# Layer 1 linear attention: division of the per-chunk K·V products between GpSimd and VectorE, and timing of the first expert-weight loads

A Trainium2 kernel in raw Bass, reviewed for correctness before it was run.

## The reference

~~~python
import numpy as np
import jax
import jax.numpy as jnp
def _softmax(x, axis=-1):
    return jax.nn.softmax(x, axis=axis)
def _gelu(x):
    return jax.nn.gelu(x, approximate=True)
def _silu(x):
    return jax.nn.silu(x)
def _sigmoid(x):
    return jax.nn.sigmoid(x)
def _layernorm(x, axis=-1, eps=1e-05):
    m = jnp.mean(x, axis=axis, keepdims=True)
    v = jnp.var(x, axis=axis, keepdims=True)
    return (x - m) / jnp.sqrt(v + eps)
def _scatter_add(tgt, idx, src, axis=0):
    return tgt.at[idx].add(src)
def _segment_sum(src, seg, n):
    return jax.ops.segment_sum(src, seg, n)
kernel_name = 'mk_recurrent_d2_jaxref_r8_b607f4'
def setup_inputs(seed: int=0):
    np.random.seed(seed)
    _w = jnp.asarray
    def _L0_attn_setup():
        import jax, jax.numpy as jnp
        import numpy as np
        B, N, D, H = (4, 256, 128, 16)
        HD = D // H
        key = jax.random.key(seed)
        k1, k2, k3 = jax.random.split(key, 3)
        scale = 1.0 / np.sqrt(D)
        return {'x': jax.random.normal(k1, (B, N, D), dtype=jnp.float32), 'w_qkv': jax.random.normal(k2, (D, 3 * D), dtype=jnp.float32) * scale, 'b_qkv': jnp.zeros((3 * D,), dtype=jnp.float32), 'w_proj': jax.random.normal(k3, (D, D), dtype=jnp.float32) * scale, 'b_proj': jnp.zeros((D,), dtype=jnp.float32)}
    _L0_attn_in = _L0_attn_setup()
    def _L0_ffn_setup():
        import jax, jax.numpy as jnp
        import numpy as np
        D = 128
        F = 352
        E = 8
        TOP_K = 2
        key = jax.random.key(seed)
        ks = jax.random.split(key, 6)
        std = 0.02
        x = jax.random.normal(ks[0], (2, 256, D), dtype=jnp.float32)
        router_w = jax.random.normal(ks[1], (D, E), dtype=jnp.float32) * std
        w1 = jax.random.normal(ks[2], (E, D, F), dtype=jnp.float32) * std
        v1 = jax.random.normal(ks[3], (E, D, F), dtype=jnp.float32) * std
        w2 = jax.random.normal(ks[4], (E, F, D), dtype=jnp.float32) * std
        bias = jnp.zeros((D,), dtype=jnp.float32)
        return {'x': x, 'router_w': router_w, 'w1': w1, 'v1': v1, 'w2': w2, 'bias': bias}
    _L0_ffn_in = _L0_ffn_setup()
    def _L1_attn_setup():
        import jax, jax.numpy as jnp
        import numpy as np
        B, L, D, H = (2, 256, 128, 16)
        d = D // H
        key = jax.random.key(seed)
        ks = jax.random.split(key, 6)
        X = jax.random.normal(ks[0], (B, L, D), dtype=jnp.float32)
        scale = 0.02
        Wq = scale * jax.random.normal(ks[1], (D, D), dtype=jnp.float32)
        Wk = scale * jax.random.normal(ks[2], (D, D), dtype=jnp.float32)
        Wv = scale * jax.random.normal(ks[3], (D, D), dtype=jnp.float32)
        Wc = scale * jax.random.normal(ks[4], (D, D), dtype=jnp.float32)
        Ltri = scale * jax.random.normal(ks[5], (H, d, d), dtype=jnp.float32)
        return {'X': X, 'Wq': Wq, 'Wk': Wk, 'Wv': Wv, 'Wc': Wc, 'Ltri': Ltri}
    _L1_attn_in = _L1_attn_setup()
    def _L1_ffn_setup():
        import jax, jax.numpy as jnp
        import numpy as np
        E, K = (8, 2)
        B, S, H, F = (2, 256, 128, 512)
        EPS = 1e-12
        def _expert_ffn(xf, Wi_e, bi_e, Wg_e, bg_e, Wo_e, bo_e, g_e, b_e):
            h = jax.nn.gelu(xf @ Wi_e + bi_e, approximate=False) * jax.nn.sigmoid(xf @ Wg_e + bg_e)
            r = xf + (h @ Wo_e + bo_e)
            mu = jnp.mean(r, axis=-1, keepdims=True)
            var = jnp.mean(jnp.square(r - mu), axis=-1, keepdims=True)
            return (r - mu) * jax.lax.rsqrt(var + EPS) * g_e + b_e
        key = jax.random.key(seed)
        ks = jax.random.split(key, 8)
        s = 0.02
        return {'x': jax.random.normal(ks[0], (B, S, H), jnp.float32), 'Wr': jax.random.normal(ks[1], (H, E), jnp.float32) * s, 'br': jnp.zeros((E,), jnp.float32), 'Wi': jax.random.normal(ks[2], (E, H, F), jnp.float32) * s, 'bi': jnp.zeros((E, F), jnp.float32), 'Wg': jax.random.normal(ks[3], (E, H, F), jnp.float32) * s, 'bg': jnp.zeros((E, F), jnp.float32), 'Wo': jax.random.normal(ks[4], (E, F, H), jnp.float32) * s, 'bo': jnp.zeros((E, H), jnp.float32), 'gamma': jnp.ones((E, H), jnp.float32), 'beta': jnp.zeros((E, H), jnp.float32)}
    _L1_ffn_in = _L1_ffn_setup()
    _d = {'L0_attn_x': _L0_attn_in['x'], 'L0_attn_w_qkv': _L0_attn_in['w_qkv'], 'L0_attn_b_qkv': _L0_attn_in['b_qkv'], 'L0_attn_w_proj': _L0_attn_in['w_proj'], 'L0_attn_b_proj': _L0_attn_in['b_proj'], 'L0_ffn_router_w': _L0_ffn_in['router_w'], 'L0_ffn_w1': _L0_ffn_in['w1'], 'L0_ffn_v1': _L0_ffn_in['v1'], 'L0_ffn_w2': _L0_ffn_in['w2'], 'L0_ffn_bias': _L0_ffn_in['bias'], 'L1_attn_Wq': _L1_attn_in['Wq'], 'L1_attn_Wk': _L1_attn_in['Wk'], 'L1_attn_Wv': _L1_attn_in['Wv'], 'L1_attn_Wc': _L1_attn_in['Wc'], 'L1_attn_Ltri': _L1_attn_in['Ltri'], 'L1_ffn_Wr': _L1_ffn_in['Wr'], 'L1_ffn_br': _L1_ffn_in['br'], 'L1_ffn_Wi': _L1_ffn_in['Wi'], 'L1_ffn_bi': _L1_ffn_in['bi'], 'L1_ffn_Wg': _L1_ffn_in['Wg'], 'L1_ffn_bg': _L1_ffn_in['bg'], 'L1_ffn_Wo': _L1_ffn_in['Wo'], 'L1_ffn_bo': _L1_ffn_in['bo'], 'L1_ffn_gamma': _L1_ffn_in['gamma'], 'L1_ffn_beta': _L1_ffn_in['beta']}
    _x0 = _d['L0_attn_x']
    _d['L0_attn_x'] = jax.random.normal(jax.random.fold_in(jax.random.key(seed), 1), (8, 512, 128), dtype=_x0.dtype)
    del _x0
    return _d
def reference(L0_attn_x, L0_attn_w_qkv, L0_attn_b_qkv, L0_attn_w_proj, L0_attn_b_proj, L0_ffn_router_w, L0_ffn_w1, L0_ffn_v1, L0_ffn_w2, L0_ffn_bias, L1_attn_Wq, L1_attn_Wk, L1_attn_Wv, L1_attn_Wc, L1_attn_Ltri, L1_ffn_Wr, L1_ffn_br, L1_ffn_Wi, L1_ffn_bi, L1_ffn_Wg, L1_ffn_bg, L1_ffn_Wo, L1_ffn_bo, L1_ffn_gamma, L1_ffn_beta):
    def _L0_attn_ref(x, w_qkv, b_qkv, w_proj, b_proj):
        import jax, jax.numpy as jnp
        import numpy as np
        B, N, D, H = (4, 256, 128, 16)
        HD = D // H
        b, n, c = x.shape
        h, hd = (H, HD)
        qkv = x @ w_qkv + b_qkv
        qkv = qkv.reshape(b, n, 3, h, hd)
        q = jnp.transpose(qkv[:, :, 0], (0, 2, 1, 3))
        k = jnp.transpose(qkv[:, :, 1], (0, 2, 1, 3))
        v = jnp.transpose(qkv[:, :, 2], (0, 2, 1, 3))
        attn = jnp.einsum('bhqd,bhkd->bhqk', q, k) * hd ** (-0.5)
        attn = jax.nn.softmax(attn, axis=-1)
        out = jnp.einsum('bhqk,bhkd->bhqd', attn, v)
        out = jnp.transpose(out, (0, 2, 1, 3)).reshape(b, n, c)
        return out @ w_proj + b_proj
    def _L0_ffn_ref(x, router_w, w1, v1, w2, bias):
        import jax, jax.numpy as jnp
        import numpy as np
        D = 128
        F = 352
        E = 8
        TOP_K = 2
        B, S, d = x.shape
        xt = x.reshape(B * S, d)
        scores = jax.nn.softmax(xt @ router_w, axis=-1)
        expert_weights, expert_idx = jax.lax.top_k(scores, TOP_K)
        h = jax.nn.gelu(jnp.einsum('td,edf->tef', xt, w1), approximate=False) * jnp.einsum('td,edf->tef', xt, v1)
        y = jnp.einsum('tef,efd->ted', h, w2)
        yk = jnp.take_along_axis(y, expert_idx[:, :, None], axis=1)
        out = jnp.sum(expert_weights[:, :, None] * yk, axis=1) + bias
        return out.reshape(B, S, d)
    def _L1_attn_ref(X, Wq, Wk, Wv, Wc, Ltri):
        import jax, jax.numpy as jnp
        import numpy as np
        B, L, D, H = (2, 256, 128, 16)
        d = D // H
        Bsz, Lq, Dm = X.shape
        Q = (X @ Wq.T).reshape(Bsz, Lq, H, d)
        K = (X @ Wk.T).reshape(Bsz, Lq, H, d)
        V = (X @ Wv.T).reshape(Bsz, Lq, H, d)
        KV = jnp.einsum('blhd,blhe->blhde', K, V)
        KVc = jnp.cumsum(KV, axis=1)
        Y = jnp.einsum('blhd,blhde->blhe', Q, KVc)
        mask = jnp.tril(jnp.ones((1, d, d), dtype=X.dtype))
        Lm = Ltri * mask
        Bm = Lm @ jnp.swapaxes(Lm, -2, -1)
        Y = jnp.einsum('hed,blhd->blhe', Bm, Y)
        Y = Y.reshape(Bsz, Lq, Dm)
        return Y @ Wc.T
    def _L1_ffn_ref(x, Wr, br, Wi, bi, Wg, bg, Wo, bo, gamma, beta):
        import jax, jax.numpy as jnp
        import numpy as np
        E, K = (8, 2)
        B, S, H, F = (2, 256, 128, 512)
        EPS = 1e-12
        def _expert_ffn(xf, Wi_e, bi_e, Wg_e, bg_e, Wo_e, bo_e, g_e, b_e):
            h = jax.nn.gelu(xf @ Wi_e + bi_e, approximate=False) * jax.nn.sigmoid(xf @ Wg_e + bg_e)
            r = xf + (h @ Wo_e + bo_e)
            mu = jnp.mean(r, axis=-1, keepdims=True)
            var = jnp.mean(jnp.square(r - mu), axis=-1, keepdims=True)
            return (r - mu) * jax.lax.rsqrt(var + EPS) * g_e + b_e
        b, s, h = x.shape
        T = b * s
        xf = x.reshape(T, h)
        probs = jax.nn.softmax(xf @ Wr + br, axis=-1)
        topw, topi = jax.lax.top_k(probs, K)
        topw = topw / jnp.sum(topw, axis=-1, keepdims=True)
        c = jnp.zeros((T, E), x.dtype).at[jnp.arange(T)[:, None], topi].set(topw)
        y = jax.vmap(_expert_ffn, in_axes=(None, 0, 0, 0, 0, 0, 0, 0, 0))(xf, Wi, bi, Wg, bg, Wo, bo, gamma, beta)
        out = jnp.einsum('te,eth->th', c, y)
        return out.reshape(b, s, h)
    x = L0_attn_x
    xn = _layernorm(x, axis=-1)
    s = _L0_attn_ref(xn, L0_attn_w_qkv, L0_attn_b_qkv, L0_attn_w_proj, L0_attn_b_proj)
    g = _silu(_L0_ffn_ref(xn, L0_ffn_router_w, L0_ffn_w1, L0_ffn_v1, L0_ffn_w2, L0_ffn_bias))
    x = x + s * g
    xn = _layernorm(x, axis=-1)
    s = _L1_attn_ref(xn, L1_attn_Wq, L1_attn_Wk, L1_attn_Wv, L1_attn_Wc, L1_attn_Ltri)
    g = _silu(_L1_ffn_ref(xn, L1_ffn_Wr, L1_ffn_br, L1_ffn_Wi, L1_ffn_bi, L1_ffn_Wg, L1_ffn_bg, L1_ffn_Wo, L1_ffn_bo, L1_ffn_gamma, L1_ffn_beta))
    x = x + s * g
    return x
_drawn_inputs = setup_inputs
def setup_inputs(seed=0):
    import zlib
    import numpy as np
    out = dict(_drawn_inputs(seed))
    spreads = {'L0_attn_b_qkv': (0.0, 0.8),
     'L0_attn_b_proj': (0.0, 0.8),
     'L0_ffn_bias': (0.0, 0.8),
     'L1_ffn_br': (0.0, 0.8),
     'L1_ffn_bi': (0.0, 0.8),
     'L1_ffn_bg': (0.0, 0.8),
     'L1_ffn_bo': (0.0, 0.8),
     'L1_ffn_gamma': (1.0, 0.6),
     'L1_ffn_beta': (0.0, 0.8)}
    factors = {'L0_attn_w_qkv': 8.0,
     'L0_attn_w_proj': 7.379,
     'L0_ffn_router_w': 8.0,
     'L0_ffn_w1': 8.0,
     'L0_ffn_v1': 8.0,
     'L0_ffn_w2': 8.0,
     'L1_attn_Wq': 8.0,
     'L1_attn_Wk': 8.0,
     'L1_attn_Wv': 8.0,
     'L1_attn_Wc': 8.0,
     'L1_attn_Ltri': 8.0,
     'L1_ffn_Wr': 8.0,
     'L1_ffn_Wi': 8.0,
     'L1_ffn_Wg': 8.0,
     'L1_ffn_Wo': 8.0}
    for name, (base, spread) in spreads.items():
        noise = np.random.default_rng([zlib.crc32(name.encode()), seed]).standard_normal(out[name].shape)
        drawn = base * np.exp(spread * noise) if base else spread * noise
        out[name] = jnp.asarray(drawn.astype(out[name].dtype))
    for name, factor in factors.items():
        out[name] = (out[name] * factor).astype(out[name].dtype)
    return out
~~~

## The kernel before

This version passed the check below.

Parts that the change does not touch are left out, as marked.

~~~python
from contextlib import ExitStack
import concourse.bass as bass
from concourse import mybir
F32 = mybir.dt.float32
F32R = mybir.dt.float32r
BF16 = mybir.dt.bfloat16
I32 = mybir.dt.int32
U32 = mybir.dt.uint32
ALU = mybir.AluOpType
ACT = mybir.ActivationFunctionType
AX = mybir.AxisListType.X
P = 128
EXPERTS = 8
SEQS = 8
SEQ = 512
QT = SEQ // P
TOK_TILES = SEQS * QT
HEADS = 16
HD = 8
GROUPS = 4
TILE = 512
TILES = 23
CHOICES = 2 * TOK_TILES
EPS_LN = 1e-5
EPS_EXPERT = 1e-12
def build(nc, x, w_qkv, b_qkv, w_proj, b_proj, router_w, w1, v1, w2, ffn_bias,
          Wq, Wk, Wv, Wc, Ltri, Wr, br, Wi, bi, Wg, bg, Wo, bo, gamma, beta, out):
    D = x.shape[2]
    F0 = w1.shape[2]
    F1 = Wi.shape[2]
    SCALE = float(HD) ** -0.5
    CH = [[(0, 128), (128, 128), (256, F0 - 256)], [(c * 128, 128) for c in range(F1 // 128)]]
    DX = D + 2
    slots_x = [nc.dram_tensor(f"slots_x{L}", [TILES * TILE, DX], F32, kind="Internal").ap() for L in range(2)]
    TOKENS, TOKEN_ROW = SEQS * SEQ, TILES * TILE
    token_y = nc.dram_tensor("token_y", [TOKEN_ROW + 2 * TOKENS, D], F32, kind="Internal").ap()
    halves_w = [nc.dram_tensor(f"halves_w{L}", [EXPERTS, P, 2, 2 * (F0, F1)[L]], F32, kind="Internal").ap()
                for L in range(2)]
    q_halves = nc.dram_tensor("q_halves", [SEQS, HEADS, 32, SEQ], F32, kind="Internal").ap()
    k_halves = nc.dram_tensor("k_halves", [SEQS, HEADS, 32, SEQ], F32, kind="Internal").ap()
    ctx = ExitStack()
    with ctx:
        def sb(name, shape, dt=F32):
            return ctx.enter_context(nc.sbuf_tensor(name, shape, dt))
        def sem(name):
            return ctx.enter_context(nc.semaphore(name))
        ps = ctx.enter_context(nc.psum_tensor("ps", [P, 8, 512], F32))
# ... lines 48 to 107 left out
        ntile = sb("ntile", [P, EXPERTS])
        first = sb("first", [P, EXPERTS])
        off = sb("off", [P, EXPERTS])
        posw = sb("posw", [P, CHOICES, EXPERTS])
# ... lines 112 to 130 left out
        def stage():
            space = ExitStack()
            count = [0]
            def take(*shape, dt=F32):
                count[0] += 1
                return space.enter_context(nc.sbuf_tensor(f"stage{len(stages)}_{count[0]}", [P, *shape], dt)
# ... lines 137 to 141 left out
        NZ = TILES * TILE // P
        SLOT_PARTS = [(a, min(a + 12, NZ)) for a in range(0, NZ, 12)]
        N_SLOT = 16 * len(SLOT_PARTS)
        LOADS_AT, LOADS = 12 * SEQ, 8 * F1 + 14 * D + 8 * DX
# ... lines 146 to 244 left out
        xs_in = [sem(f"xs_in{n}") for n in range(4)]
        kv_even_set, kv_odd_set = sem("kv_even_set"), sem("kv_odd_set")
        qkv_mm, qkv_set, qT_mm, qT_set, state_mm, state_set = (
            sem("qkv_mm"), sem("qkv_set"), sem("qT_mm"), sem("qT_set"), sem("state_mm"), sem("state_set"))
# ... lines 249 to 253 left out
        def seq_of(tile, b):
            return tile[:, b, :] if isinstance(b, int) else tile[:, bass.ds(b, 1), :].rearrange("p a n -> p (a n)")
        def rows_of(tile, b):
            return tile[:, b * QT:(b + 1) * QT, :] if isinstance(b, int) else tile[:, bass.ds(b * QT, QT), :]
        def split3(pe, out_ap, w_hi_ap, w_lo_ap, x_hi_ap, x_lo_ap, start=True, stop=True):
            pe.matmul(out_ap, w_hi_ap, x_hi_ap, start=start, stop=False)
            pe.matmul(out_ap, w_hi_ap, x_lo_ap, start=False, stop=False)
            return pe.matmul(out_ap, w_lo_ap, x_hi_ap, start=False, stop=stop)
        def steps(eng, step):
            class Now:
                def __init__(self, u):
# ... lines 265 to 267 left out
                    self.halves = u % GROUPS == 3 and -1 <= u < 25
                    self.first = u < 1
                    self.even, self.tail_even, self.load_even = (n // GROUPS % 2 for n in (u, u - 1, u + 1))
            for u in range(-3, 1):
                step(u, u % GROUPS, u // GROUPS, Now(u))
            for u in range(1, 33):
                step(u, u % GROUPS, u // GROUPS, Now(u))
        def chunk_head(step, first=-4, end=0):
            for m in range(first, end):
                step(m, m, 0, lambda n, m=m: 0 <= m + n < TOK_TILES)
        def chunk_steps(eng, step, first=0):
            for m in range(first, TOK_TILES + 3):
                step(m, m, 0, lambda n, m=m: 0 <= m + n < TOK_TILES)
        def load_output(eng, b, n):
# ... lines 282 to 284 left out
        def turned_bank(L, b):
            return b % 2 if L else (0, 1, 3, 4)[b % 4]
        def outer_product(eng, s):
            four = [P, HEADS, HD, HD]
# ... lines 289 to 295 left out
        def bank_of(i):
            return 1 if i == 15 else i % 3
        def head_rows(tile, g, j):
            return tile[32 * j:32 * j + 32, g, :]
# ... lines 300 to 303 left out
        N_A, N_B = 4, 12
        X_PARTS = ((0, 2), (2, 4), (4, SEQS))
        PIECE = [(L, w, side, e) for L, pair in enumerate(((w1, v1), (Wi, Wg)))
                 for e in range(EXPERTS) for side, w in enumerate(pair)]
        PIECES = len(PIECE) // 2
        NDN = [2, 2]
        block = ctx.enter_context(nc.Block())
        @block.sync
        def _(sp):
# ... lines 313 to 338 left out
            def store_halves(b):
                for o, dst in enumerate((k_halves, q_halves)):
                    sp.wait_ge(lo_set, b * 2 + (o + 1))
                    for n, half_rows in enumerate(((Hi, Lo, Hi), (Hi, Hi, Lo))[o]):
                        rows = (dst[b, :, 8 * n:8 * n + 8, :] if isinstance(b, int) else
                                dst[bass.ds(b, 1), :, 8 * n:8 * n + 8, :].rearrange("a h r n -> (a h) r n"))
                        sp.dma_start(rows, half_rows[:, 1 - o, :].bitcast(F32)).then_inc(halves_out, 16)
            def load_group(u, g, bw):
                if not (isinstance(u, int) and u < 1):
                    sp.wait_ge(st_mm, u * 16)
                elif u >= -1:
                    sp.wait_ge(s_mm, u * 16 + 17)
                sp.wait_ge(halves_out, bw * 96 + 96)
                g3 = (g + 3) % GROUPS
                def rows_of_heads(src, h0, h1, n):
                    rows = src[bw, h0:h1, 0:n, :] if isinstance(bw, int) else \
                        src[bass.ds(bw, 1), h0:h1, 0:n, :].rearrange("a h r n -> (a h) r n")
                    return rows.rearrange("h r n -> (h r) n")
                for j in range(4):
                    sp.dma_start(Ks[32 * j:32 * j + 24, g3, :].bitcast(F32),
                                 rows_of_heads(k_halves, 4 * g3 + j, 4 * g3 + j + 1, 24)).then_inc(group_in[g3 % 2], 16)
                sp.dma_start(Qs[:, g3, :].bitcast(F32),
                             rows_of_heads(q_halves, 4 * g3, 4 * g3 + 4, 32)).then_inc(group_in[g3 % 2], 16)
            def attend(u, g, b, now):
                if now.load:
                    load_group(u, g, b if g == 0 else b + 1)
                if now.low:
                    max_rows(u + 1, (g + 1) % 2, (g + 1) % GROUPS)
                if now.halves:
                    store_halves(b + 2)
            store_halves(0)
            sp.wait_ge(ld_b, 16 * N_B)
            sp.wait_ge(ks_const, GROUPS)
            steps(sp, attend)
            def expert_loads(L, first=False):
                nch = len(CH[L])
                F = (F0, F1)[L]
                down = (w2, Wo)[L]
                def expert_of(i):
                    return sp.value_load(eid[0:1, bass.ds(i, 1)], min_val=0, max_val=EXPERTS - 1)
                def load_up(i, r, e=None):
                    e = expert_of(i) if e is None else e
                    sp.dma_start(wu[:, r, :, 0:2 * F].bitcast(F32),
                                 halves_w[L][bass.ds(e, 1), :, :, :].rearrange("a p h n -> (a p) h n")
                                 ).then_inc(up_in[L][r], 16)
                def load_x(i, r, e=None):
                    sp.dma_start(xg[:, r, :, :].rearrange("p k d -> p (k d)"),
                                 slots_x[L][bass.ds(i * TILE, TILE), :].rearrange("(p k) d -> p (k d)", p=P)
                                 ).then_inc(xg_in[L][r], 16)
                    if L == 1 and e is not None:
                        load_bo(r, e)
                def load_bo(r, e):
                    sp.dma_start(bo_row[:, r, :], bo[bass.ds(e, 1), :].to_broadcast([P, D])).then_inc(xg_in[1][r], 16)
                def load_down(i, r, e=None):
                    e = expert_of(i) if e is None else e
                    wd = down[bass.ds(e, 1), :, :].rearrange("a f n -> (a f) n")
                    if L == 0:
                        sp.dma_start(wdn[:, r, 0:2, :],
                                     wd[0:2 * P, :].rearrange("(c p) n -> p c n", p=P)).then_inc(dn_in[L][r], 16)
                        sp.dma_start(wdn[0:F - 2 * P, r, 2, :], wd[2 * P:F, :]).then_inc(dn_in[L][r], 16)
                    else:
                        sp.dma_start(wdn[:, r, :, :],
                                     wd.rearrange("(c p) n -> p c n", p=P)).then_inc(dn_in[L][r], 16)
                        sp.dma_start(ebcol[:, r, :],
                                     ebias[:, bass.ds(e, 1), :].rearrange("p a n -> p (a n)")).then_inc(dn_in[L][r], 16)
                def load_vecs(i, r, e=None):
                    e = expert_of(i) if e is None else e
                    for n, w in enumerate((gamma, beta)):
                        sp.dma_start(vecs[:, r, n, :],
                                     w[bass.ds(e, 1), :].to_broadcast([P, D])).then_inc(vec_in[r], 16)
                def first_weights():
                    sp.wait_ge(pos_set[L], 2)
                    sp.wait_ge(halves_out, SEQS * 96)
                    for r in range(2):
                        sp.wait_ge(halves_stored[r], 16 * PIECES)
                    for i in range(2):
                        e = expert_of(i)
                        load_up(i, i, e)
                        load_down(i, i, e)
                        if L == 1:
                            load_bo(i, e)
                            load_vecs(i, i, e)
                if first:
                    first_weights()
                    return
                sp.wait_ge(scattered[L], 16 * CHOICES)
                for i in range(2):
                    load_x(i, i)
                def refill(i, r, down=True):
                    e1 = expert_of(i + 1) if down else None
                    e2 = expert_of(i + 2)
                    if down:
                        sp.wait_ge(down_mm[L], i * nch)
                        load_down(i + 1, 1 - r, e1)
                    sp.wait_ge(gT_mm[L], i + 1)
                    sp.wait_ge(ids_set[L], i + 1)
                    if L == 1:
                        sp.wait_ge(xb_set, i + 1)
                    load_x(i + 2, r, e2)
                    sp.wait_ge(up_mm[L], (i + 1) * nch)
                    load_up(i + 2, r, e2)
                    if L == 1 and down:
                        sp.wait_ge(y_set[1], i)
                        load_vecs(i + 1, 1 - r, e1)
                refill(0, 0, down=False)
                refill(1, 1)
                for k in range(1, TILES // 2 - 1):
                    refill(k * 2, 0)
                    refill(k * 2 + 1, 1)
                refill(TILES - 3, 0)
                sp.wait_ge(down_mm[L], (TILES - 2) * nch)
                load_down(TILES - 1, 0)
                if L == 1:
                    sp.wait_ge(y_set[1], TILES - 2)
                    load_vecs(TILES - 1, 0)
            def load_outputs(L):
                for r in range(2):
                    sp.wait_ge(y_stored[L][r], 64 * ((TILES + 1 - r) // 2))
                for b in range(SEQS):
                    if b >= 4:
                        sp.wait_ge(z_ready[L], b - 3)
                    load_output(sp, b, 0)
            def store_out(b):
                sp.wait_ge(x_set[1], b + 1)
                sp.dma_start(out[b, :, :].rearrange("(t p) d -> p t d", p=P),
                             xres[:, QT * b:QT * (b + 1), :]).then_inc(stored, 16)
            expert_loads(0, first=True)
            expert_loads(0)
            load_outputs(0)
            def load_chunk(m, s, k, now):
                if now(4):
                    if now(0):
                        sp.wait_ge(qkv_mm, m + 1)
                    b, c = chunk_of(s + 4, k)
                    for n, src in enumerate((xT_hi, xT_lo)):
                        sp.dma_start(xs[:, s % 4, n, :].bitcast(F32),
                                     seq_of(src, b)[:, c * P:(c + 1) * P].bitcast(F32)).then_inc(xs_in[s % 4], 16)
                if m == 6:
                    expert_loads(1, first=True)
            sp.wait_ge(xlo_set[1], 2)
            chunk_head(load_chunk)
            sp.wait_ge(xlo_set[1], SEQS)
            chunk_steps(sp, load_chunk)
            expert_loads(1)
            load_outputs(1)
            for b in range(SEQS):
                store_out(b)
            sp.wait_ge(stored, 16 * SEQS)
        @block.gpsimd
        def _(pool):
            def fill(ap, value):
                pool.memset(ap, value).then_inc(pool_con, 1)
            fill(ident[:, :], 0.0)
            fill(before[:, :], 1.0)
            fill(ones_b[:, :], 1.0)
            fill(before64[:, :], 1.0)
            fill(ones64[:, :], 1.0)
            fill(causal[:, :], 1.0)
            fill(before8[:, :, :], 1.0)
            fill(half[:, :], -0.5)
            fill(one_row[:, :], 1.0)
            fill(kmask[:, :], 1.0)
            pool.wait_ge(pool_con, 10)
            def keep(ap, pattern, base, mult, op=ALU.is_ge, fill_with=0.0):
                pool.affine_select(out=ap, in_=ap, compare_op=op, fill=fill_with, base=base,
                                   pattern=pattern, channel_multiplier=mult).then_inc(pool_con, 1)
# ... lines 505 to 570 left out
            def load_piece(n):
                L, w, side, e = PIECE[n]
                F = (F0, F1)[L]
# ... lines 574 to 593 left out
            def outer(m):
                pool.wait_ge(qkv_set, m + 1)
                if m >= 4:
                    pool.wait_ge(sum_mm, m - 3)
                outer_product(pool, m).then_inc(kv_odd_set if m % 2 else kv_even_set, 1)
            def token_root(L, b):
                t = slice(b * QT, (b + 1) * QT)
                pool.wait_ge(veps_set[L], b + 1)
                pool.tensor_tensor(rstd[:, t], veps[:, t], half[:, t], ALU.pow).then_inc(rstd_set[L], 1)
            def gated(L, b):
                r = b % 2
                pool.wait_ge(silu_set[L], b + 1)
                pool.tensor_tensor(sg[:, r, :, :], sg[:, r, :, :], rows_of(attn, b), ALU.mult).then_inc(gated_set, 1)
            def norm_and_scatter(L):
                if L == 0:
                    pool.wait_ge(slots_zero, 2 * N_SLOT)
                else:
                    pool.wait_ge(xn_set[1], SEQS)
                    for m in range(4):
                        outer(m)
                for n in range(2):
                    if n == 1:
                        pool.wait_ge(scattered[L], 16 * TOK_TILES)
                    pool.wait_ge(xn_set[L], SEQS)
                    pool.iota(xn[:, :, D:D + 1], [[P, TOK_TILES], [0, 1]], base=TOKEN_ROW + n * TOKENS, channel_multiplier=1,
                              allow_small_or_imprecise_dtypes=True).then_inc(row_set, 1)
                    pool.wait_ge(pos_set[L], 1)
                    pool.tensor_copy(xn[:, :, D + 1:DX], wsel[:, :, n:n + 1]).then_inc(row_set, 1)
                    pool.wait_ge(row_set, 4 * L + 2 * n + 2)
                    for t in range(TOK_TILES):
                        c = 2 * t + n
                        m = (n * TOK_TILES + t) // 4 * 2 + 4
                        if L == 1 and t % 4 == 2 and m < TOK_TILES - 2:
                            outer(m)
                        pool.indirect_dma_start(
                            out=slots_x[L], out_offset=bass.IndirectOffsetOnAxis(ap=pos[:, c:c + 1], axis=0),
                            in_=xn[:, t, :], in_offset=None).then_inc(scattered[L], 16)
                        if L == 0 and t % 2 == 1:
                            piece = n * (TOK_TILES // 2) + t // 2
                            if piece >= 5:
                                pool.wait_ge(onorm_set, piece - 4)
                            split_piece(piece)
            def experts(L):
                def add_bias(i, r, k):
                    pool.wait_ge(xg_in[L][r], (k + 1) * 32)
                    if not (isinstance(i, int) and i < 2):
                        pool.wait_ge(y_read[L], i - 1)
                    pool.tensor_tensor(xb[:, r, :, :], xg[:, r, :, 0:D],
                                       spread(bo_row[:, r, :], 1, [P, 4, D]), ALU.add).then_inc(xb_set, 1)
                def root(i, r):
                    pool.wait_ge(evar_set, i + 1)
                    pool.tensor_tensor(everstd[:, r, :], everstd[:, r, :], half[:, 0:4], ALU.pow
                                       ).then_inc(erstd_set, 1)
                def rows_of_tile(i, r):
                    pool.wait_ge(ids_set[L], i + 1)
                    if not (isinstance(i, int) and i < 2):
                        pool.wait_ge(y_stored[L][r], (i - r) * 32)
                    pool.tensor_copy(ids_now[:, r, :], ids[:, i, :] if isinstance(i, int) else
                                     ids[:, bass.ds(i, 1), :].rearrange("p a q -> p (a q)")).then_inc(ids_now_set[L], 1)
                def scatter(i, r, part=range(4)):
                    if 0 in part:
                        pool.wait_ge(ids_now_set[L], i + 1)
                    if L == 0:
                        pool.wait_ge(y_read[0], i + 1)
                    else:
                        pool.wait_ge(rows_weighted, i * 4 + (part[-1] + 1))
                    pool.sem_inc(rows_go, 1)
                    for q in part:
                        pool.indirect_dma_start(
                            out=token_y, out_offset=bass.IndirectOffsetOnAxis(ap=ids_now[:, r, q:q + 1], axis=0),
# ... lines 664 to 680 left out
                def tile(i, r, k):
                    add_bias(i, r, k)
                    rows = not (isinstance(i, int) and i < 2)
                    if rows:
                        rows_of_tile(i - 2, r)
# ... lines 686 to 721 left out
        def _(pe):
# ... lines 723 to 742 left out
            def norm(L):
                def router(b):
                    pe.wait_ge(xhi_set[L], b + 1)
                    pe.wait_ge(xlo_set[L], b + 1)
                    for t in range(QT):
                        at = (b * QT + t) * 2 * EXPERTS
                        tok = slice(t * P, (t + 1) * P)
                        pe.matmul(ps[:, 2, at:at + 2 * EXPERTS], xT_hi[:, b, tok],
                                  wr[:, L, :, :].rearrange("p n e -> p (n e)"), start=True, stop=False,
                                  skip_group_check=True)
                        mm = pe.matmul(ps[:, 2, at:at + EXPERTS], xT_lo[:, b, tok], wr[:, L, 0, :],
                                       start=False, stop=True, skip_group_check=True)
                    mm.then_inc(logit_mm[L], 1)
                back = 2 - L
# ... lines 757 to 788 left out
            def positions(L, bank, col, pbank):
# ... lines 790 to 793 left out
                pe.matmul(ps[:, pbank, :], before[:, :], hot_b[:, :, :, :].rearrange("p t k e -> p (t k e)"),
                          start=True, stop=False)
                pe.matmul(ps[:, pbank, :], ones64[:, :], carry[:, :, :].rearrange("p c e -> p (c e)"),
                          start=False, stop=True).then_inc(pos_mm[L], 1)
            def attend(u, g, b, now):
                v, g2 = u + 2, (g + 2) % GROUPS
                for t in range(4):
# ... lines 801 to 808 left out
                    for j in range(4):
                        i = t * 4 + j
                        if now.main:
                            if now.first and i == 0:
                                pe.wait_ge(e_set[0], 2)
                            if not (now.first and i < 3):
                                pe.wait_ge(exp_set, u * 16 + read_before(i))
                            pe.matmul(ps[:, 2 + bank_of(i), :], head_rows(Ks, g, j)[:, t * P:(t + 1) * P],
                                      head_rows(Qs, g, j), start=True, stop=True).then_inc(st_mm, 1)
                        if now.max:
                            if not (isinstance(v, int) and v * 16 + i < 3):
                                pe.wait_ge(max_set, v * 16 + read_before(i))
                            j2 = max_head(j)
# ... lines 822 to 825 left out
                        if j == 2 and t >= 1 and now.main:
                            if t == 1:
                                if not now.first:
                                    pe.wait_ge(o_read, u)
                                pe.wait_ge(vaug_set, b + 1)
# ... lines 831 to 847 left out
                    if t == 1 and now.tail:
                        if now.low:
                            pe.wait_ge(mhi_set, u + 2)
                            pe.wait_ge(mlo_set, u + 2)
                        else:
                            pe.wait_ge(onorm_set, u - 1)
                        pe.wait_ge(o_read, u)
# ... lines 855 to 907 left out
            def experts(L):
                F = (F0, F1)[L]
                nch = len(CH[L])
                last = nch - 1
                def turn(i, r, k):
                    pe.wait_ge(xg_in[L][r], (k + 1) * (16, 32)[L])
                    if not (isinstance(i, int) and i == 0):
                        pe.wait_ge(ghi_set[L], i)
                        pe.wait_ge(glo_set[L], i)
                    for q in range(4):
                        mm = pe.transpose(ps[:, 0, q * P:(q + 1) * P], xg[:, r, q, 0:D], ident[:, :])
                    mm.then_inc(gT_mm[L], 1)
                def up(i, r, f, k, fresh=False):
                    n, par = i * nch + f, (r * nch + f) % 2
                    at, M = CH[L][f]
# ... lines 923 to 926 left out
                    for bank, col, done, free in ((1, 0, gate_mm, act_set), (2, F, up_mm, (h_set, act_set)[L])):
                        if not fresh:
                            pe.wait_ge(free[L], n - 1)
                        c = slice(col + at, col + at + M)
                        split3(pe, ps[0:M, bank + 2 * par, :], wu[:, r, 0, c], wu[:, r, 1, c],
                               gT_hi[:, r, :], gT_lo[:, r, :]).then_inc(done[L], 1)
                def down(i, r, f, k, fresh=False):
                    n, par = i * nch + f, (r * nch + f) % 2
                    M = CH[L][f][1]
                    pe.wait_ge(h_set[L], n + 1)
                    if f == 0:
                        pe.wait_ge(dn_in[L][r], (k + 1) * 16 * NDN[L])
                        if not fresh:
                            pe.wait_ge(y_read[L], i - 1)
                    for q in range(4):
# ... lines 942 to 944 left out
                    mm.then_inc(down_mm[L], 1)
                def tile(i, r, k, fresh=False, more=True):
                    for f in range(nch):
                        if f < last:
# ... lines 949 to 958 left out
                for k in range(1, TILES // 2):
                    for r in range(2):
                        tile(k * 2 + r, r, k)
                tile(TILES - 1, 0, TILES // 2, more=False)
            def chunk(m, s, k, now):
                if now(3):
# ... lines 965 to 971 left out
                    pe.matmul(bank, xs[:, r, 0, :], w[1], start=False, stop=False)
                    pe.matmul(bank, xs[:, r, 1, :], w[0], start=False, stop=True).then_inc(qkv_mm, 1)
                if now(-3):
                    pe.wait_ge(y1T_set, m - 2)
# ... lines 976 to 979 left out
                if now(0):
                    if s % 2 == 0:
                        pe.wait_ge(kv_even_set, k * 4 + (s // 2 + 1))
                    else:
                        pe.wait_ge(kv_odd_set, k * 4 + (s // 2 + 1))
# ... lines 985 to 1029 left out
        def _(act):
# ... lines 1031 to 1083 left out
            def experts(L):
                nch = len(CH[L])
                def high_rows(i, r):
                    act.wait_ge(gT_mm[L], i + 1)
                    act.activation(gT_hi[:, r, :], ps[:, 0, :], copy_f).then_inc(ghi_set[L], 1)
                def tile(i, r, k, first=False, last=False):
                    for f in range(nch):
                        n, par, M = i * nch + f, (r * nch + f) % 2, CH[L][f][1]
# ... lines 1092 to 1108 left out
                        if L == 1 and last and f == 3:
                            weighted(i - 1, 1 - r, range(4))
                def weighted(i, r, part):
                    act.wait_ge(y_set[1], i + 1)
                    for q in part:
# ... lines 1114 to 1208 left out
        def _(dve):
# ... lines 1210 to 1315 left out
            def first_tiles():
# ... lines 1317 to 1319 left out
                link(dve.tensor_tensor(cmp8[:, :, :], before8[:, :, :], spread(ntile[:, :], 1, E3), ALU.mult))
                link(dve.tensor_reduce(first[:, :], cmp8[:, :, :], AX, ALU.add))
                link(dve.tensor_scalar(off[:, :], first[:, :], float(TILE), None, ALU.mult))
            def tile_experts():
                N3 = [1, TILES, EXPERTS - 1]
                link(dve.tensor_tensor(ecmp[:, :, :], spread(first[0:1, 1:EXPERTS], 1, N3),
                                       spread(tile_no[:, :], 2, N3), ALU.is_le))
                return dve.tensor_reduce(eidf[:, :], ecmp[:, :, :], AX, ALU.add)
# ... lines 1328 to 1353 left out
            def attend(u, g, b, now):
                gt, v = (g + 3) % GROUPS, u + 2
                for t in range(4):
                    for j in range(4):
# ... lines 1358 to 1369 left out
                        if (t, j) == (1, 0) and now.low:
                            dve.wait_ge(mhi_set, u + 2)
                            dve.wait_ge(nmT_mm, u + 2)
                            if not (isinstance(u, int) and u + 1 < 2):
                                dve.wait_ge(m_in, u * 32)
                            r = (g + 1) % 2
# ... lines 1376 to 1393 left out
            def experts(L):
                nch = len(CH[L])
                def low_rows(i, r):
                    dve.wait_ge(gT_mm[L], i + 1)
                    dve.wait_ge(ghi_set[L], i + 1)
                    if not (isinstance(i, int) and i < 2):
                        dve.wait_ge(y_read[L], i - 1)
                    dve.tensor_copy(wrow[:, r, :], xg[:, r, :, D + 1])
                    dve.tensor_copy(ids[:, i, :] if isinstance(i, int) else
                                    ids[:, bass.ds(i, 1), :].rearrange("p a q -> p (a q)"),
                                    xg[:, r, :, D]).then_inc(ids_set[L], 1)
                    dve.tensor_tensor(gT_lo[:, r, :], ps[:, 0, :], gT_hi[:, r, :].bitcast(F32),
                                      ALU.subtract).then_inc(glo_set[L], 1)
                def weighted(i, r, k):
                    dve.wait_ge(down_mm[L], (i + 1) * nch)
                    dve.wait_ge(ids_set[L], i + 1)
                    if not (isinstance(i, int) and i < 2):
                        dve.wait_ge(y_stored[L][r], (i - r) * 32)
                    for q in range(4):
# ... lines 1413 to 1415 left out
                def residual(i, r, k):
                    dve.wait_ge(ids_set[1], i + 1)
                    if not (isinstance(i, int) and i < 2):
                        dve.wait_ge(rows_weighted, (i - 1) * 4)
                    dve.tensor_copy(wnow[:, r, :], wrow[:, r, :])
# ... lines 1421 to 1450 left out
                def normalize(i, r, k):
                    y = res[:, r, :, :]
                    dve.wait_ge(erstd_set, i + 1)
                    dve.wait_ge(xhat_set, i + 1)
                    if not (isinstance(i, int) and i < 2):
                        dve.wait_ge(y_stored[L][r], (i - r) * 32)
                    for q in range(4):
                        ins = dve.scalar_tensor_tensor(ysb[:, r, q, :], y[:, q, :], everstd[:, r, q:q + 1], vecs[:, r, 1, :],
                                                       ALU.mult, ALU.add)
                    ins.then_inc(y_set[L], 1)
                def tile(i, r, k, first=False, last=False):
                    for f in range(nch):
                        n, par, M = i * nch + f, (r * nch + f) % 2, CH[L][f][1]
                        dve.wait_ge(act_set[L], n + 1)
                        if not (first and r == 0 and f < 2):
                            dve.wait_ge(down_mm[L], n - 1)
                        if L == 0:
                            dve.wait_ge(up_mm[L], n + 1)
                            dve.tensor_tensor(hT[0:M, par, :], ps[0:M, 2 + 2 * par, :], gact[0:M, par, :],
                                              ALU.mult).then_inc(h_set[L], 1)
                        else:
                            dve.scalar_tensor_tensor(hT[:, par, :], gsig[:, par, :], 1.0, gact[:, par, :],
                                                     ALU.add, ALU.mult).then_inc(h_set[L], 1)
                        if L == 0 and f == 0 and not (first and r == 0):
                            weighted(i - 1, 1 - r, k - 1 + r)
                        if f == 1 and not last:
                            low_rows(i + 1, 1 - r)
                        if L == 1 and not (first and r == 0):
                            endings = ((residual,), (variance,), (center,), (normalize,))
                            if last:
                                endings = ((residual,), (variance,), (center, normalize), ())
                            for ending in endings[f]:
                                ending(i - 1, 1 - r, k - 1 + r)
                low_rows(0, 0)
                tile(0, 0, 0, first=True)
                tile(1, 1, 0, first=True)
                for k in range(1, TILES // 2):
                    tile(k * 2, 0, k)
                    tile(k * 2 + 1, 1, k)
                tile(TILES - 1, 0, TILES // 2, last=True)
                if L == 0:
                    weighted(TILES - 1, 0, TILES // 2)
                if L == 1:
                    for ending in (residual, variance, center, normalize):
                        ending(TILES - 1, 0, TILES // 2)
            def chunk(m, s, k, now):
                if s % 2 == 1 and now(2) and not (isinstance(m, int) and m < 2):
                    if isinstance(m, int) and m == 3:
                        dve.wait_ge(kv_odd_set, 2)
                    dve.wait_ge(qkv_set, m + 3)
                    if now(-2):
                        dve.wait_ge(sum_mm, m - 1)
                    outer_product(dve, s + 2).then_inc(kv_odd_set, 1)
                if isinstance(m, int) and m == 28:
                    dve.wait_ge(kv_even_set, 15)
                    dve.wait_ge(qkv_set, m + 3)
                    dve.wait_ge(sum_mm, m - 1)
                    outer_product(dve, s + 2).then_inc(kv_even_set, 1)
                if now(0):
                    dve.wait_ge(sum_mm, m + 1)
                    if now(-1):
                        dve.wait_ge(y1_set, m)
                    bank = 2 * (s % 2)
                    sums = ps[:, bank:bank + 2, :].rearrange("p n (h e d) -> p (n h) e d", e=HD, d=HD)
                    q = qkv[:, s % 4, 0, :].rearrange("p (h d) -> p h d", d=HD)
                    dve.tensor_tensor(qkv_sum, sums, spread(q, 2, [P, HEADS, HD, HD]), ALU.mult
                                      ).then_inc(weigh_set, 1)
                    if s % 8 < 6:
                        dve.wait_ge(state_mm, states_until(s, k))
                        if now(-4):
                            dve.wait_ge(y1T_mm, m - 3)
                        dve.tensor_tensor(state[:, s % 8, :], ps[:, 7, s % 2 * D:(s % 2 + 1) * D],
                                          head_block[:, :, :].rearrange("p h e -> p (h e)"), ALU.mult
                                          ).then_inc(state_set, 1)
                    dve.wait_ge(weigh_set, m + 1)
                    if now(-4):
                        dve.wait_ge(y1T_mm, m - 3)
                    dve.tensor_reduce(y1[:, s % 4, :].rearrange("p (h e) -> p h e", e=HD), qkv_sum, AX, ALU.add
                                      ).then_inc(y1_set, 1)
            def combine(L):
                def weigh(b):
                    r = b % 2
# ... lines 1533 to 1537 left out
                def product(b):
# ... lines 1539 to 1541 left out
                    if L == 0:
                        link(ins)
                    else:
                        ins.then_inc(gated_set, 1)
                def add(b):
# ... lines 1547 to 1603 left out
_INS = ['L0_attn_x', 'L0_attn_w_qkv', 'L0_attn_b_qkv', 'L0_attn_w_proj', 'L0_attn_b_proj', 'L0_ffn_router_w',
# ... lines 1605 to 1607 left out
def kernel(**inputs):
    import numpy as np
    import concourse.bacc as bacc
    from concourse.bass_utils import run_bass_kernel_spmd
    nc = bacc.Bacc("TRN2", target_bir_lowering=False, num_devices=1)
    arrays, args = {}, []
    for name in _INS:
        a = np.ascontiguousarray(inputs[name])
        arrays[f"in_{name}"] = a
        args.append(nc.dram_tensor(f"in_{name}", a.shape, mybir.dt.from_np(a.dtype), kind="ExternalInput").ap())
    shape = inputs['L0_attn_x'].shape
    args.append(nc.dram_tensor("out_x", shape, F32, kind="ExternalOutput").ap())
# ... lines 1620 to 1623 left out
~~~

## The change

The version evens out the work in layer 1's attention loop. GpSimd, which also issues the token scatters, gives the K·V products of chunks 12 and 22 to VectorE, which already made the odd chunks from 5 on and chunk 30; waits on `kv_even_set` keep the even products in chunk order. The loads of the first two layer 1 expert weight sets no longer go out in one burst at step 6. They are cut into four parts and issued at steps 8, 12, 16 and 20, between the chunk loads.

~~~diff
--- before.py
+++ after.py
@@ -369,9 +369,9 @@
             store_halves(0)
             sp.wait_ge(ld_b, 16 * N_B)
             sp.wait_ge(ks_const, GROUPS)
             steps(sp, attend)
-            def expert_loads(L, first=False):
+            def expert_loads(L, first=()):
                 nch = len(CH[L])
                 F = (F0, F1)[L]
                 down = (w2, Wo)[L]
                 def expert_of(i):
@@ -405,22 +405,25 @@
                     e = expert_of(i) if e is None else e
                     for n, w in enumerate((gamma, beta)):
                         sp.dma_start(vecs[:, r, n, :],
                                      w[bass.ds(e, 1), :].to_broadcast([P, D])).then_inc(vec_in[r], 16)
-                def first_weights():
+                def first_weights(parts):
                     sp.wait_ge(pos_set[L], 2)
                     sp.wait_ge(halves_out, SEQS * 96)
                     for r in range(2):
                         sp.wait_ge(halves_stored[r], 16 * PIECES)
-                    for i in range(2):
+                    for part in parts:
+                        i = part // 2
                         e = expert_of(i)
-                        load_up(i, i, e)
-                        load_down(i, i, e)
-                        if L == 1:
-                            load_bo(i, e)
-                            load_vecs(i, i, e)
+                        if part % 2 == 0:
+                            load_up(i, i, e)
+                        else:
+                            load_down(i, i, e)
+                            if L == 1:
+                                load_bo(i, e)
+                                load_vecs(i, i, e)
                 if first:
-                    first_weights()
+                    first_weights(first)
                     return
                 sp.wait_ge(scattered[L], 16 * CHOICES)
                 for i in range(2):
                     load_x(i, i)
@@ -461,9 +464,9 @@
             def store_out(b):
                 sp.wait_ge(x_set[1], b + 1)
                 sp.dma_start(out[b, :, :].rearrange("(t p) d -> p t d", p=P),
                              xres[:, QT * b:QT * (b + 1), :]).then_inc(stored, 16)
-            expert_loads(0, first=True)
+            expert_loads(0, first=range(4))
             expert_loads(0)
             load_outputs(0)
             def load_chunk(m, s, k, now):
                 if now(4):
@@ -472,10 +475,10 @@
                     b, c = chunk_of(s + 4, k)
                     for n, src in enumerate((xT_hi, xT_lo)):
                         sp.dma_start(xs[:, s % 4, n, :].bitcast(F32),
                                      seq_of(src, b)[:, c * P:(c + 1) * P].bitcast(F32)).then_inc(xs_in[s % 4], 16)
-                if m == 6:
-                    expert_loads(1, first=True)
+                if m in (8, 12, 16, 20):
+                    expert_loads(1, first=(m // 4 - 2,))
             sp.wait_ge(xlo_set[1], 2)
             chunk_head(load_chunk)
             sp.wait_ge(xlo_set[1], SEQS)
             chunk_steps(sp, load_chunk)
@@ -622,9 +625,11 @@
                     pool.wait_ge(row_set, 4 * L + 2 * n + 2)
                     for t in range(TOK_TILES):
                         c = 2 * t + n
                         m = (n * TOK_TILES + t) // 4 * 2 + 4
-                        if L == 1 and t % 4 == 2 and m < TOK_TILES - 2:
+                        if L == 1 and t % 4 == 2 and m < TOK_TILES - 2 and m not in (12, 22):
+                            if m in (14, 24):
+                                pool.wait_ge(kv_even_set, m // 2)
                             outer(m)
                         pool.indirect_dma_start(
                             out=slots_x[L], out_offset=bass.IndirectOffsetOnAxis(ap=pos[:, c:c + 1], axis=0),
                             in_=xn[:, t, :], in_offset=None).then_inc(scattered[L], 16)
@@ -1500,10 +1505,10 @@
                     dve.wait_ge(qkv_set, m + 3)
                     if now(-2):
                         dve.wait_ge(sum_mm, m - 1)
                     outer_product(dve, s + 2).then_inc(kv_odd_set, 1)
-                if isinstance(m, int) and m == 28:
-                    dve.wait_ge(kv_even_set, 15)
+                if m + 2 in (12, 22, 30):
+                    dve.wait_ge(kv_even_set, m // 2 + 1)
                     dve.wait_ge(qkv_set, m + 3)
                     dve.wait_ge(sum_mm, m - 1)
                     outer_product(dve, s + 2).then_inc(kv_even_set, 1)
                 if now(0):
~~~

## The check

The check is the build for the chip, then a run in the instruction-level simulator with its race detector on. The run must end, and the outputs must be finite and agree with the reference within bounds. The ways it can end:

A. it passes
B. a data race: two accesses to the same memory (SBUF, PSUM or DRAM) that nothing orders, a PSUM bank conflict among them
C. a semaphore race: a wait that different increments can meet, or an increment or clear that is not ordered with a wait and can change what the wait sees
D. deadlock or hang: instructions wait on each other for ever, whether the build finds the cycle, the simulator stops, or the run times out
E. NaN or inf turns up in an output or on the way
F. wrong values: finite, but they differ from the reference by more than the check allows
G. a read of memory that was never written or still holds another tile's data, or an access out of bounds
H. the build refuses the kernel: no space, an operand or instruction that the hardware rules do not allow, or a check of the builder such as low-precision accumulation
I. the chip stops the program with an error

## The review, before the run

**Order of increments on `kv_even_set` (highest risk).** The semaphore now changes hands between two engines several times.
- GpSimd makes chunks 0 and 2 before the scatters. In the scatter loop `m = (n * TOK_TILES + t) // 4 * 2 + 4` at `t % 4 == 2` gives 4 to 18 for n=0 and 20 to 28 for n=1, now without 12 and 22.
- GpSimd's chunks 0, 2, 4, 6, 8, 10 bring the count to 6. VectorE at m=10 waits for `m // 2 + 1` = 6 and makes chunk 12, giving 7.
- GpSimd waits for 14 // 2 = 7 before chunk 14. Chunks 14, 16, 18, 20 give 11.
- VectorE at m=20 waits for 11 and makes chunk 22, giving 12. GpSimd waits for 24 // 2 = 12, then 24, 26, 28 give 15.
- VectorE at m=28 waits for 15 and makes chunk 30, giving 16.

Every change of engine has a wait in each direction, so no two increments compete for a value. PE waits for `k * 4 + (s // 2 + 1)` with k=0: 6 for chunk 10, 7 for chunk 12, 16 for chunk 30. Each value means exactly that chunk. GpSimd makes 13, VectorE 3, in total 16.

**Product buffer.** GpSimd's `sum_mm >= m - 3` is a reuse distance of four. VectorE's `sum_mm >= m - 1` for chunk m+2 is the same number: 9 for chunk 12, meaning PE has finished chunk 8. GpSimd's earlier write of chunk 8 is ordered by the count of 6. Its later write of chunk 16 follows the count of 7 and `sum_mm` 13. Safe.

**Inputs in `qkv`.** `qkv_set >= m + 3` covers chunk m+2. VectorE's read of `qkv` ends before `kv_even_set` 7, which precedes PE's sum for chunk 12 and VectorE's weighing of it. The chain that protects a slot before reuse therefore looks the same as for odd chunks. ScalarE's own wait is not shown.

**Deadlock.** At m=10 VectorE now blocks on GpSimd's chunk 10. In the same step it needs `sum_mm >= 11`, and PE cannot give that without the same product. GpSimd's chunk 10 needs `qkv_set` 11 and `sum_mm` 7, both behind VectorE's finished step 9. `qkv_set` 13 comes from PE's step 9, where chunk 12's matmuls precede sum 9. Odd steps already wait at this distance. GpSimd's wait for 7 needs only VectorE's step 10, before its weighing, and GpSimd already waited there for `sum_mm` 11. At m=20 the count 11 comes from n=1, t=2, behind `xn_set`, `scattered`, `pos_set`, `row_set` and `outer`'s own waits for `qkv_set` 21 and `sum_mm` 17. No cycle found.

**Dropped `isinstance(m, int)`.** `chunk_head` and `chunk_steps` pass Python ints, so `m + 2 in (12, 22, 30)` is an ordinary test. It is true at m=10, 20 and 28, none of which takes the odd branch.

**Weight loads.** `m // 4 - 2` at 8, 12, 16, 20 gives parts 0, 1, 2, 3.
- Even parts load `wu`; odd parts load `wdn`, `ebcol`, `bo_row` and `vecs`, with `i = part // 2`. Each load happens once.
- `(0,)` and `range(4)` are truthy and `()` is falsy, so the later plain calls still take the main path.
- Layer 0 keeps its order of loads.
- Increments are unchanged: `up_in` 16, `dn_in` 32 (`NDN` is 2), `vec_in` 32. `xg_in[1]` gets 16 from `load_bo` and 16 from `load_x`, against a wait for 32.
- The old waits stay in front of every part. Moving the writes later cannot uncover an earlier reader. Expert work for layer 1 still needs `load_x`, which SP issues after `chunk_steps`, so nothing shown needs the weights sooner.
- Each part makes its own `value_load`, with a short life. Registers are no concern, since `refill` does the same throughout.

**Numerics and rules.** The same `outer_product` runs on either engine, and VectorE already made an even chunk (30). No PSUM operand or new shape appears.

The place that deserves the least trust is the new `dve.wait_ge(qkv_set, m + 3)` on even steps, because ScalarE's part of the loop is hidden. Step 28 already carried it.

A 91%, B 2%, C 2%, D 3%, E 0.3%, F 0.7%, G 0.4%, H 0.5%, I 0.1%.

Forecast: A

## The result

The version passed the check. It also gave the right result on a Trainium2 chip.

## An earlier try

An earlier version of this change failed with a semaphore race:

~~~text
SemaphoreRace: Pool (I-3926) waits for semaphore $140 scattered1 >= 256, which can be met by Pool (I-3809) (incremented it to 16), Pool (I-3812) (incremented it to 32), Pool (I-3818) (incremented it to 48), Pool (I-3821) (incremented it to 64), Pool (I-3824) (incremented it to 80), Pool (I-3827) (incremented it to 96), Pool (I-3833) (incremented it to 112), Pool (I-3836) (incremented it to 128), Pool (I-3839) (incremented it to 144), Pool (I-3842) (incremented it to 160), Pool (I-3848) (incremented it to 176), Pool (I-3851) (incremented it to 192), Pool (I-3854) (incremented it to 208), Pool (I-3857) (incremented it to 224), Pool (I-3863) (incremented it to 240), Pool (I-3866) (incremented it to 256) and also by Pool (I-3869) (incremented it to 272), Pool (I-3872) (incremented it to 288), Pool (I-3875) (incremented it to 304), Pool (I-3878) (incremented it to 320), Pool (I-3881) (incremented it to 336), Pool (I-3884) (incremented it to 352), Pool (I-3891) (incremented it to 368), Pool (I-3894) (incremented it to 384), Pool (I-3897) (incremented it to 400), Pool (I-3900) (incremented it to 416), Pool (I-3906) (incremented it to 432), Pool (I-3909) (incremented it to 448), Pool (I-3912) (incremented it to 464), Pool (I-3915) (incremented it to 480), Pool (I-3921) (incremented it to [cut]
~~~

From that version to this one:

~~~diff
--- before.py
+++ after.py
@@ -608,29 +608,28 @@
                 pool.wait_ge(silu_set[L], b + 1)
                 pool.tensor_tensor(sg[:, r, :, :], sg[:, r, :, :], rows_of(attn, b), ALU.mult).then_inc(gated_set, 1)
             def norm_and_scatter(L):
                 if L == 0:
                     pool.wait_ge(slots_zero, 2 * N_SLOT)
                 else:
                     pool.wait_ge(xn_set[1], SEQS)
                     for m in range(4):
                         outer(m)
-                half_tiles = TOK_TILES // 2
-                for n, t0, t1 in ((0, 0, TOK_TILES), (1, 0, half_tiles), (1, half_tiles, TOK_TILES)):
+                for n in range(2):
                     if n == 1:
-                        pool.wait_ge(scattered[L], 16 * t1)
+                        pool.wait_ge(scattered[L], 16 * TOK_TILES)
                     pool.wait_ge(xn_set[L], SEQS)
-                    pool.iota(xn[:, t0:t1, D:D + 1], [[P, t1 - t0], [0, 1]], base=TOKEN_ROW + n * TOKENS + t0 * P,
-                              channel_multiplier=1, allow_small_or_imprecise_dtypes=True).then_inc(row_set, 1)
+                    pool.iota(xn[:, :, D:D + 1], [[P, TOK_TILES], [0, 1]], base=TOKEN_ROW + n * TOKENS, channel_multiplier=1,
+                              allow_small_or_imprecise_dtypes=True).then_inc(row_set, 1)
                     pool.wait_ge(pos_set[L], 1)
-                    pool.tensor_copy(xn[:, t0:t1, D + 1:DX], wsel[:, t0:t1, n:n + 1]).then_inc(row_set, 1)
-                    pool.wait_ge(row_set, 6 * L + 2 * (n + (t0 > 0)) + 2)
-                    for t in range(t0, t1):
+                    pool.tensor_copy(xn[:, :, D + 1:DX], wsel[:, :, n:n + 1]).then_inc(row_set, 1)
+                    pool.wait_ge(row_set, 4 * L + 2 * n + 2)
+                    for t in range(TOK_TILES):
                         c = 2 * t + n
                         m = (n * TOK_TILES + t) // 4 * 2 + 4
                         if L == 1 and t % 4 == 2 and m < TOK_TILES - 2 and m not in (12, 22):
                             if m in (14, 24):
                                 pool.wait_ge(kv_even_set, m // 2)
                             outer(m)
                         pool.indirect_dma_start(
                             out=slots_x[L], out_offset=bass.IndirectOffsetOnAxis(ap=pos[:, c:c + 1], axis=0),
                             in_=xn[:, t, :], in_offset=None).then_inc(scattered[L], 16)
~~~

## Which parts matter

Each of these was run through the same check:

- the change without its part at lines 373 to 373 (from `def expert_loads(L, first=False):`) of the kernel before: passed the check
- the change without its part at lines 626 to 1505 (from `if L == 1 and t % 4 == 2 and m < TOK_TILES - 2:`) of the kernel before: passed the check

## Why

**Even chunks.** `kv_even_set` now receives increments from two engines, in alternating stretches.
- GpSimd makes chunks 0, 2, 4, 6, 8 and 10, which brings the count to 6. VectorE at m=10 passes `dve.wait_ge(kv_even_set, m // 2 + 1)` at 6 and makes chunk 12, the seventh.
- GpSimd passes `pool.wait_ge(kv_even_set, m // 2)` at 7 before chunk 14.
- The exchange repeats at 11 and 12 for chunk 22, and at 15 for chunk 30. GpSimd adds 13 and VectorE 3, sixteen in all.

PE's wait `k * 4 + (s // 2 + 1)`, with k = 0 in `chunk_steps`, therefore names exactly one chunk for each value.

The two waits guard opposite directions. Without GpSimd's wait at 7, its chunk 14 is held only by `qkv_set` 15 and `sum_mm` 11, and neither of these names chunk 12. Chunk 14 takes the `qkv` slot (`s % 4`) of chunk 10, which VectorE weighs after it makes chunk 12, so ScalarE's hidden wait for that slot may already order the two products. The wait at 7 states that order in the code that is printed. Without VectorE's wait at 6, `sum_mm` 9 shows only that PE has consumed chunk 8, so chunk 10 could still be missing. Neither slip was run.

**Reuse of the product buffer.** GpSimd waits for `sum_mm` m - 3 before chunk m. VectorE waits for m - 1 before chunk m + 2. Both mean that the sum four chunks back is done: for chunk 12 the value is 9, which covers chunk 8.

**The scatter wait, where the earlier try failed.** That try cut the second scatter pass in two and waited for `16 * t1`, which is 256 at its first half.
- All 32 scatters of the first pass had been issued by then, enough for 512. The detector reports that 256 "can be met by" the increments up to 256 "and also by" those to 272 and beyond.
- The DMA page of the Trainium skill says that nothing orders DMAs across the 16 DMA engines, and that increments of several DMAs in flight on one semaphore can fill a count together. A count of 256 therefore does not say that the first sixteen scatters have finished, while `iota` is about to overwrite columns of `xn` that the scatters read.
- By the same count its next wait, 512, came after 48 scatters and was ambiguous too. The cut message does not show that one.

The present `pool.wait_ge(scattered[L], 16 * TOK_TILES)` asks for 512 when exactly 32 scatters have been issued. Only all of them can meet it. Sync's `16 * CHOICES` is likewise the full total of 64.

**Weight loads.** `m // 4 - 2` gives 0, 1, 2 and 3 at steps 8, 12, 16 and 20, so each of the four parts goes out once and the increment totals do not change. Every part repeats the old waits. Had part 3 been left off the list, `dn_in[1][1]` would fall short of its first wait for 32. The next load for that slot waits for tile 1's own down product, so the kernel would hang (not run).

**Runs with a part left out.** With the old default `first=False` the kernel passed, so the default is only a falsy value. With the old division of chunks it passed too, so the split weight loads hold without the new division.

**Not settled.** The new division with the old burst of loads was not run. The body of `outer_product` and ScalarE's side of the loop are not printed, so the buffer layout is inferred from the waits. Whether each new wait is necessary was not tested.

## On a chip

This version also gave the right result on a Trainium2 chip, so correctness there is not open for that run. Nothing shown tells whether it is faster. The SBUF page of the Trainium skill says that a VectorE instruction with two SBUF inputs and a GpSimd instruction that reads SBUF can block each other, so moving products between these engines may change timing in a way that a correctness pass does not measure.

## The review in hindsight

The forecast was right. The deciding step was writing out `kv_even_set` chunk by chunk: 6 before chunk 12, 7 before chunk 14, 11 and 12 around chunk 22, and 15 before chunk 30. It then checked that each change of engine has a wait in each direction. The deadlock paragraph adds the other half, since it traces what GpSimd's chunk 10 needs before VectorE blocks on it at m=10.

The place it trusted least, `dve.wait_ge(qkv_set, m + 3)` on even steps, gave no trouble, and step 28 had already carried that wait.

The review names `scattered` only in passing and does not count it. The change leaves that wait alone, so this is no error. It is, however, the semaphore on which the earlier try failed, and the check is short: 32 scatters issued, 512 awaited.

## What to carry to other kernels

When work on one semaphore is divided between two engines, write out the count at every change of engine and look for a wait in each direction, so that each value names one piece of work. When a loop that issues DMAs is cut into smaller pieces, compare each wait with everything issued so far: a wait below that total can be met by the wrong transfers when the uncounted ones are in flight together with the counted ones, because DMA completions are not ordered. When a burst of loads is split, check that every part goes out exactly once and that the totals still equal the waits.
